# A change to a kernel

A Trainium2 kernel in raw Bass. Each change is traced through the code before it is run; then its result is given, and at the end why.

## The inputs

From the reference program:

~~~python
kernel_name = 'mk_hybrid_d1_jaxref_r4_891d67'
~~~

The reference program's inputs, by name, type and shape:

~~~text
L0_attn_a_x: float32 [8, 512, 256]
L0_attn_a_w_qkv: float32 [256, 3072]
L0_attn_a_w_out: float32 [1024, 256]
L0_attn_a_b_out: float32 [256]
L0_attn_b_w_aq: float32 [256, 8, 128]
L0_attn_b_w_ak: float32 [256, 8, 128]
L0_attn_b_w_av: float32 [256, 8, 128]
L0_attn_b_w_ao: float32 [8, 128, 256]
L0_ffn_norm_w: float32 [256]
L0_ffn_gate_w: float32 [8, 256]
L0_ffn_gate_b: float32 [8]
L0_ffn_mlp1_w: float32 [8, 512, 256]
L0_ffn_mlp1_b: float32 [8, 512]
L0_ffn_mlp2_w: float32 [8, 256, 256]
L0_ffn_mlp2_b: float32 [8, 256]
~~~

## The kernel

This version passes the check below. Parts that the changes do not touch are left out, as marked.

~~~python
from contextlib import ExitStack
import numpy as np
import concourse.bass as bass
from concourse import mybir
F32 = mybir.dt.float32
F32R = mybir.dt.float32r
I32 = mybir.dt.int32
U32 = mybir.dt.uint32
ALU = mybir.AluOpType
ACT = mybir.ActivationFunctionType
AX = mybir.AxisListType.X
NB, N, D = 8, 512, 256
TT = N // 128
NT = NB * TT
NU = NB * 8
E, HID = 8, 256
NS = 2 * NT + E - 1
# ... lines 18 to 21 left out
PARTS = ((0,), (1, 3), (2,))
LIMIT, ALPHA = 7.0, 1.702
EPS = float(np.finfo(np.float32).eps)
K1, L1 = 6, 40
L2 = NS - L1
# ... lines 27 to 37 left out
def program(nc, T):
# ... lines 39 to 43 left out
    with ctx:
        def sb(name, shape, dt=F32, c=ctx):
            return c.enter_context(nc.sbuf_tensor(name, shape, dt))
        bank = [ctx.enter_context(nc.psum_tensor(f"bank{i}", [128, 512], F32)) for i in range(8)]
# ... lines 48 to 52 left out
        w1hD, w1lD = dram("w1hD", [128, E, 1024]), dram("w1lD", [128, E, 1024])
# ... lines 54 to 60 left out
        ident = cst[:, C_ID:C_ID + 128]
# ... lines 62 to 72 left out
        w2 = sb("w2", [128, NT])
# ... lines 74 to 88 left out
        on = sb("on", [128, NSP], F32R)
# ... lines 90 to 109 left out
        d_w1s, p_w1, d_w1o, d_w, d_w2 = (sem(n) for n in ("d_w1s", "p_w1", "d_w1o", "d_w", "d_w2"))
# ... lines 111 to 117 left out
        class Phase:
            def __init__(self, s, nx):
                self.m_x, self.m_qk, self.m_v, self.m_s = (sem(n + s) for n in ("m_x", "m_qk", "m_v", "m_s"))
                self.m_t, self.m_o, self.m_y = (sem(n + s) for n in ("m_t", "m_o", "m_y"))
# ... lines 122 to 141 left out
        def top_two(e, q, piece, bt, lg, v8, i8, if8, dv):
# ... lines 143 to 167 left out
            else:
# ... lines 169 to 173 left out
                e.tensor_tensor(w2[:, g0:g0 + TT], w1[:, g0:g0 + TT], dv[:], ALU.mult).then_inc(q.v_w, 1)
# ... lines 175 to 227 left out
        def gather(e, ph, q, a):
            if a == 0:
                e.wait_ge(r_ls, 4 * ph + 2)
                e.wait_ge(q.d_h, 16 * K1)
                e.wait_ge(q.p_xs, NB - 2)
            if a == L1:
                e.wait_ge(r_ls, 4 * ph + 4)
                e.wait_ge(q.d_h, 16 * NB)
            if a > 3:
                e.wait_ge(f_x, NS * ph + a - 3)
            rows = hD[ph][0:K1 * N] if a < L1 else hD[ph]
            e.indirect_dma_start(Gs[ph][:, a % 4], None, rows, bass.IndirectOffsetOnAxis(
                ap=idx[:, a:a + 1], axis=0)).then_inc(d_g[a % 4], 16)
# ... lines 241 to 345 left out
        def attention_a():
            c = ExitStack()
            def b(name, shape, dt=F32):
                return sb(f"{name}_0", shape, dt, c)
# ... lines 350 to 353 left out
            with c:
# ... lines 355 to 357 left out
                W1h = W1A[:].rearrange("p x k n -> p x (k n)")
# ... lines 359 to 393 left out
                def tensor(e):
                    def turn4(src, kc, out, o=bank[7]):
                        for t in range(TT):
                            i = e.transpose(o[:, t * 128:(t + 1) * 128], src[:, t, kc * 128:(kc + 1) * 128], ident)
# ... lines 398 to 403 left out
                    def proj_qk(u, j):
# ... lines 405 to 421 left out
                        i.then_inc(q.m_qk, 1)
                    def proj_v(g, t):
                        bt, half = divmod(g, 2)
                        c0 = 2048 + half * 512
                        if bt == 0 and t == 0:
                            e.wait_ge(a_whi, SPLIT_AT[4 + half])
                            e.wait_ge(v_wlo, SPLIT_AT[4 + half])
                        if half == 0 and t == 0:
# ... lines 430 to 445 left out
                        o, ts = bank[v_bank(g, t)][:], slice(t * 128, (t + 1) * 128)
# ... lines 447 to 451 left out
                        i.then_inc(q.m_v, 1)
                    def scores(h, t):
# ... lines 454 to 456 left out
                        ts = slice(t * 128, w)
# ... lines 458 to 474 left out
                    def turn_p(h, part):
# ... lines 476 to 482 left out
                        for cc in PARTS[part]:
                            for t in range(cc, TT):
                                i = e.transpose(o[:, at:at + 128],
                                                P[:, h % 3, OFF[t] + cc * 128:OFF[t] + cc * 128 + 128], ident)
                                at += 128
                        i.then_inc(q.m_t, 1)
                    def attend(u):
# ... lines 490 to 503 left out
                        i.then_inc(q.m_o, 1)
                    def outproj(bt, half):
                        if half:
# ... lines 507 to 517 left out
                        if bt == 0 and half == 0:
                            e.wait_ge(d_wo, 16)
                        for t2 in range(2):
                            t = half * 2 + t2
# ... lines 522 to 558 left out
                    for u in range(NU):
                        bt, p = divmod(u, 8)
                        nx = bt + 1 < NB
                        for hl in range(2):
                            h = 2 * u + hl
                            if h + 2 < 2 * NU:
# ... lines 565 to 574 left out
                            if u + 2 + hl < NU:
# ... lines 576 to 605 left out
                def scalar(e):
                    def split(n):
                        cn, kc = SPLIT[n]
                        cs = slice(cn * 512, (cn + 1) * 512)
# ... lines 610 to 613 left out
                        e.copy(Wh[:, kc, cs], OT[:, n % 8]).then_inc(a_whi, 1)
                    def x_high(bt, kc):
                        e.wait_ge(q.m_x, turned(bt, kc))
                        if bt > 1 and kc == 0:
                            e.wait_ge(q.m_qk, 16 * bt - 16)
                            e.wait_ge(q.m_v, 8 * bt - 8)
                        e.copy(xTh[:, bt % 2, kc], x_bank(bt, kc)[:]).then_inc(q.a_xT, 1)
                    def high(u, j):
                        e.wait_ge(q.m_qk, 2 * u + j + 1)
# ... lines 623 to 626 left out
                        for hl in range(2):
                            own = slice(64 * hl, 64 * hl + 64)
                            e.copy((QS, KS)[j][own, u % 2, hl], bank[j][own, :]).then_inc(q.a_q, 1)
                    def exps(h):
# ... lines 631 to 634 left out
                        for t in range(TT):
                            ps = P[:, pb, OFF[t]:OFF[t] + (t + 1) * 128]
                            i = e.activation(ps, ps, ACT.Exp, bias=mn[:, pb, t:t + 1], scale=-1.0,
                                             accum_out=rs[:, pb, t:t + 1])
                        i.then_inc(q.a_exp, 1)
                    def copy_p(h, part):
                        n = flip(h, part)
                        cs = PARTS[part]
                        w = sum((TT - cc) * 128 for cc in cs)
                        e.wait_ge(q.m_t, n + 1)
                        if h > 1 and part == 0:
                            e.wait_ge(q.m_o, h // 2)
                        e.copy(PT[:, h % 2, PTO[cs[0]]:PTO[cs[0]] + w], bank[4 + n % 2][:, 0:w]).then_inc(q.a_pt, 1)
                    def heads(u):
                        e.wait_ge(q.m_o, u + 1)
# ... lines 650 to 667 left out
                    x_high(0, 0)
                    x_high(0, 1)
# ... lines 670 to 680 left out
                    for u in range(NU):
                        bt, p = divmod(u, 8)
                        nx = bt + 1 < NB
                        for hl in range(2):
# ... lines 685 to 692 left out
                            if h + 2 < 2 * NU:
                                exps(h + 2)
                            if u + 2 + hl < NU:
                                high(u + 2 + hl, 1 - hl)
                            if p in (1, 2) and hl == 0 and nx:
                                x_high(bt + 1, p - 1)
# ... lines 699 to 702 left out
                def vector(e):
                    def split(n):
                        cn, kc = SPLIT[n]
                        cs = slice(cn * 512, (cn + 1) * 512)
                        e.wait_ge(a_whi, n + 1)
                        e.tensor_tensor(Wl[:, kc, cs], OT[:, n % 8], Wh[:, kc, cs].bitcast(F32),
# ... lines 709 to 731 left out
                    def gate_in(bt, half):
                        if half == 0:
# ... lines 734 to 739 left out
                        for t in (2 * half, 2 * half + 1):
                            i = e.tensor_scalar(hh[:, t, 1:D], X[:, bt % 3, t, 1:D], mvs[:, 1, t, 0:1], r2[:, t:t + 1],
                                                ALU.subtract, ALU.mult)
                        if half:
                            i.then_inc(q.h_in, 1)
                    def x_low(bt, kc):
                        e.wait_ge(q.a_xT, turned(bt, kc))
                        e.tensor_tensor(xTl[:, bt % 2, kc], x_bank(bt, kc)[:], xTh[:, bt % 2, kc].bitcast(F32),
                                        ALU.subtract).then_inc(q.v_xT, 1)
                    def low(u, j):
                        k = u % 2
                        for hl in range(2):
                            own, other = (slice(64 * i, 64 * i + 64) for i in (hl, 1 - hl))
# ... lines 753 to 756 left out
                    def copy_k(u):
                        if u > 1:
                            e.wait_ge(q.m_s, 6 * u - 6)
                        for hl in range(2):
                            own, other = (slice(64 * i, 64 * i + 64) for i in (hl, 1 - hl))
                            e.wait_ge(q.a_q, 4 * u + 3 + hl)
                            e.tensor_copy(KS[other, u % 2, hl], KS[own, u % 2, hl].bitcast(F32)).then_inc(v_kd, 1)
                    def v_copy(g, t):
                        e.wait_ge(q.m_v, 4 * g + t + 1)
                        if g > 1 and t == 0:
                            e.wait_ge(q.m_o, 4 * g - 4)
                        e.tensor_copy(V[:, g % 2, t], bank[v_bank(g, t)][:]).then_inc(v_v, 1)
                    def maxima(h, t):
# ... lines 770 to 775 left out
                        e.tensor_tensor_reduce(out=P[:, pb, OFF[t]:OFF[t] + w], in0=score(h, t),
                                               in1=tab[:, 512 - w:512], scale=-SLOPES[h % 16], scalar=3e38, op0=ALU.add,
# ... lines 778 to 783 left out
                    def residual(bt, half):
                        k = bt % 3
                        e.wait_ge(q.m_y, 2 * bt + half + 1)
                        e.wait_ge(p_xb, 4 * bt + 4)
                        xh = X[:, k, 2 * half:2 * half + 2]
# ... lines 789 to 866 left out
                    x_low(0, 0)
                    x_low(0, 1)
# ... lines 869 to 892 left out
                    for u in range(NU):
                        bt, p = divmod(u, 8)
                        nx = bt + 1 < NB
                        for hl in range(2):
                            h = 2 * u + hl
                            n = h + 2
                            if n < 2 * NU:
# ... lines 900 to 906 left out
                            if p in (1, 2) and hl and nx:
                                x_low(bt + 1, p - 1)
                            if u + 2 < NU:
# ... lines 910 to 925 left out
                def gpsimd(e):
# ... lines 927 to 939 left out
                    def split_w1(i):
                        k = W1_ORDER[i]
                        raw, H = stage[:].rearrange("p a b -> p (a b)"), W1h[:, k % W1_STAY]
# ... lines 943 to 946 left out
                    def scale(h):
# ... lines 948 to 980 left out
                    scale(0)
                    for u in range(NU):
                        bt, p = divmod(u, 8)
                        scale(2 * u + 1)
                        if u == NU - 1:
                            for a in range(4):
                                gather(e, 0, q, a)
                        else:
                            scale(2 * u + 2)
# ... lines 990 to 1009 left out
                def sync(e):
# ... lines 1011 to 1015 left out
                    def fetch_x(n):
                        e.dma_start(X[:, n % 3], T["x"][n].rearrange("(t p) d -> p t d", p=128)).then_inc(q.d_x[n % 3], 16)
                    fetch_x(0)
                    e.dma_start(cst[:], T["c_cst"]).then_inc(d_cst, 16)
                    e.dma_start(bout[:], T["b_out"].partition_broadcast(128)).then_inc(d_cst, 16)
                    for n in range(12):
                        cn, kc = SPLIT[n]
                        if n == 8:
                            e.dma_start(tab[:], T["tab"][0]).then_inc(d_tab, 16)
                            e.dma_start(nw[:], T["norm_w"]).then_inc(d_gw, 16)
                            e.dma_start(gw[:], T["gate_wT"]).then_inc(d_gw, 16)
                            e.dma_start(gb[:], T["gate_b"].partition_broadcast(128)).then_inc(d_gw, 16)
                            e.dma_start(nw0[:], T["norm_w"][0, 0:1].partition_broadcast(128)).then_inc(d_gw, 16)
                            e.dma_start(gw0[:], T["gate_wT"][0, 0].partition_broadcast(128)).then_inc(d_gw, 16)
                            e.dma_start(WO[:], T["wo"][0]).then_inc(d_wo, 16)
                        if n >= 8:
                            e.wait_ge(v_wlo, n - 7)
                        e.dma_start(OT[:, n % 8], T["qkv"][0][:, kc, cn * 512:(cn + 1) * 512]).then_inc(d_st[n % 8], 16)
                    fetch_x(1)
                    fetch_x(2)
                    e.dma_start(stage[:, 0, 0:48], T["mlp_b"]).then_inc(d_b0, 16)
                    e.wait_ge(p_qs, 4)
                    e.dma_start(first_rows, T["w1"][0, :, 0:512]).then_inc(d_b0, 16)
# ... lines 1039 to 1048 left out
                    for bt in range(NB):
# ... lines 1050 to 1056 left out
                        if bt == 0:
                            e.wait_ge(d_b1, 48)
                            for i, k in enumerate(W1_ORDER):
                                if i:
                                    e.wait_ge(d_w1o, 32 * i)
                                e.dma_start(stage[:].rearrange("p a b -> p (a b)"), T["w1"][:, k]).then_inc(d_w1s, 16)
                                e.dma_start(share[:, 0:512], w0D[k].partition_broadcast(128)).then_inc(d_w1s, 16)
                                e.wait_ge(p_w1, 2 * i + 1)
                                e.dma_start(w1hD[:, k], W1h[:, k % W1_STAY].bitcast(F32)).then_inc(d_w1o, 16)
                                e.wait_ge(p_w1, 2 * i + 2)
                                e.dma_start(w1lD[:, k], stage[:].rearrange("p a b -> p (a b)")).then_inc(d_w1o, 16)
# ... lines 1068 to 1070 left out
                            e.dma_start(w1hD[0:1, :, 0:512], first[0]).then_inc(d_w1o, 16)
                            e.dma_start(w1lD[0:1, :, 0:512], first[1]).then_inc(d_w1o, 16)
                    e.wait_ge(d_w1o, 32 * E + 48)
                    e.wait_ge(q.m_qk, 2 * NU)
                    e.wait_ge(q.m_v, 64)
                    return store, None
            return (tensor, scalar, vector, gpsimd, sync), q
        def attention_b(experts_finals, q_a):
            c = ExitStack()
            def b(name, shape, dt=F32):
                return sb(f"{name}_1", shape, dt, c)
            q = Phase("b", 3)
# ... lines 1083 to 1089 stand in the diff
                xn = b("xn", [128, TT, D])
                P = b("P", [128, 2, WIDE])
                xTh = b("xTh", [128, 2, 512], F32R)
                xTl = b("xTl", [128, 2, 512], F32R)
                rp = b("rp", [128, 2, 2, 512])
                rf = b("rf", [128, 2, 512])
                yg = b("yg", [128, 4, 2, D])
                V = b("V", [128, 2, TT, 512])
                PT = b("PT", [128, 2, WIDE])
                xl = b("xl", [128, TT, D])
                mn, rs, rc = (b(n, [128, 2, 4]) for n in ("mn", "rs", "rc"))
                reach(R2 + 48 * 1024, "gap_1", c)
# ... lines 1102 to 1123 left out
                def tensor(e):
                    def turn4(src, kc, out, o=bank[7]):
                        for t in range(TT):
                            i = e.transpose(o[:, t * 128:(t + 1) * 128], src[:, t, kc * 128:(kc + 1) * 128], ident)
# ... lines 1128 to 1138 left out
                    def proj_qk(u, j):
# ... lines 1140 to 1156 left out
                        i.then_inc(q.m_qk, 1)
                    def proj_v(g, t):
                        bt, half = divmod(g, 2)
                        c0 = 2048 + half * 512
                        if bt == 0 and t == 0:
                            e.wait_ge(a_whi, 12 + SPLIT_AT[4 + half])
                            e.wait_ge(v_wlo, 12 + SPLIT_AT[4 + half])
                        if half == 0 and t == 0:
# ... lines 1165 to 1169 left out
                        o, ts = v_bank(g, t)[:], slice(t * 128, (t + 1) * 128)
# ... lines 1171 to 1175 left out
                        i.then_inc(q.m_v, 1)
                    def proj_v_first(g):
                        for kc, t in ((0, 0), (0, 1), (1, 0), (1, 1), (0, 2), (1, 2), (0, 3), (1, 3)):
# ... lines 1179 to 1185 left out
                            o, ts = v_bank(g, t)[:], slice(t * 128, (t + 1) * 128)
# ... lines 1187 to 1189 left out
                            if kc:
                                i.then_inc(q.m_v, 1)
# ... lines 1192 to 1199 left out
                    def scores(u, t):
                        k = u % 2
                        w = (t + 1) * 128
                        ts = slice(t * 128, w)
                        o = score(u, t)
                        if t == 3:
                            e.wait_ge(q.a_q, 2 * u + 2)
                            e.wait_ge(p_lo, 2 * u + 2)
# ... lines 1208 to 1220 left out
                    def turn_p(u, part):
# ... lines 1222 to 1230 left out
                        for cc in PARTS[part]:
                            for t in range(cc, TT):
                                i = e.transpose(o[:, at:at + 128],
                                                P[:, u % 2, OFF[t] + cc * 128:OFF[t] + cc * 128 + 128], ident)
                                at += 128
                        i.then_inc(q.m_t, 1)
                    def attend(u):
# ... lines 1238 to 1248 left out
                        i.then_inc(q.m_o, 1)
                    def outproj(bt, half):
                        if half:
# ... lines 1252 to 1260 left out
                        if bt == 0 and half == 0:
                            e.wait_ge(d_wo, 32)
                        for t2 in range(2):
                            t = half * 2 + t2
# ... lines 1265 to 1283 left out
                    keep_warm(e, ident, 30)
                    for t in range(TT):
                        e.wait_ge(q.v_xn, t + 1)
                        for kc in range(2):
                            i = e.transpose(bank[7 - 7 * kc][:, t * 128:(t + 1) * 128], xn[:, t, kc * 128:(kc + 1) * 128], ident)
# ... lines 1289 to 1301 left out
                    for u in range(NU):
                        bt, p = divmod(u, 8)
                        nx = bt + 1 < NB
                        if u + 1 < NU:
# ... lines 1306 to 1330 left out
                        if u + 3 < NU:
# ... lines 1332 to 1350 left out
                def scalar(e):
                    def x_high(bt, kc):
                        e.wait_ge(q.m_x, turned(bt, kc))
                        if bt:
                            e.wait_ge(q.m_qk, 16 * bt)
                            e.wait_ge(q.m_v, 8 * bt)
                        e.copy(xTh[:, kc], bank[7 - 7 * kc][:]).then_inc(q.a_xT, 1)
# ... lines 1358 to 1363 left out
                    def v_copy(g, t):
                        e.wait_ge(q.m_v, 4 * g + t + 1)
                        if g > 1 and t == 0:
                            e.wait_ge(q.m_o, 4 * g - 4)
                        e.copy(V[:, g % 2, t], v_bank(g, t)[:]).then_inc(a_v, 1)
                    def exps(u, half):
                        pb = u % 2
                        if half == 0:
# ... lines 1372 to 1374 left out
                        for t in (2 * half, 2 * half + 1):
                            ps = P[:, pb, OFF[t]:OFF[t] + (t + 1) * 128]
                            i = e.activation(ps, ps, ACT.Exp, bias=mn[:, pb, t:t + 1], scale=-1.0,
                                             accum_out=rs[:, pb, t:t + 1])
                        if half:
                            i.then_inc(q.a_exp, 1)
                    def scale(u):
                        e.wait_ge(q.v_rc, u + 1)
                        for t in range(TT):
                            ps = P[:, u % 2, OFF[t]:OFF[t] + (t + 1) * 128]
                            i = e.activation(ps, ps, ACT.Copy, scale=rc[:, u % 2, t:t + 1])
                        i.then_inc(q.n_p, 1)
                    def copy_p(u, part):
                        n = 3 * u + part
                        cs = PARTS[part]
                        w = sum((TT - cc) * 128 for cc in cs)
                        e.wait_ge(q.m_t, n + 1)
                        if u > 1 and part == 0:
                            e.wait_ge(q.m_o, u - 1)
                        e.copy(PT[:, u % 2, PTO[cs[0]]:PTO[cs[0]] + w], bank[4 + n % 2][:, 0:w]).then_inc(q.a_pt, 1)
                    def heads(u):
                        e.wait_ge(q.m_o, u + 1)
# ... lines 1397 to 1399 left out
                    def gate_in(bt):
# ... lines 1401 to 1407 left out
                        for t in range(TT):
                            i = e.activation(hh[:, t, 1:D], xl[:, t, 1:D], ACT.Copy, scale=r2[:, t:t + 1])
# ... lines 1410 to 1415 left out
                    def weigh(bt):
                        e.wait_ge(d_yg, 32 * bt)
                        for t in range(TT):
                            for j in range(2):
                                g = bt * TT + t
                                i = e.activation(yg[:, t, j], yg[:, t, j], ACT.Copy, scale=(w1, w2)[j][:, g:g + 1])
# ... lines 1422 to 1426 left out
                    x_high(0, 0)
                    x_high(0, 1)
# ... lines 1429 to 1436 left out
                    scale(0)
                    for u in range(NU):
# ... lines 1439 to 1441 left out
                        if p == 5 and nx:
                            x_high(bt + 1, 1)
# ... lines 1444 to 1447 left out
                        if u + 2 < NU:
# ... lines 1449 to 1451 left out
                        v = u + 3 < NU and (u + 3) % 4 == 0
                        if v:
                            v_copy((u + 3) // 4, 0)
                        if u + 1 < NU:
# ... lines 1456 to 1458 left out
                        if u + 1 < NU:
# ... lines 1460 to 1463 left out
                        if u + 1 < NU:
                            scale(u + 1)
# ... lines 1466 to 1474 left out
                        if p == 4 and nx:
                            x_high(bt + 1, 0)
                    return gate_in, gate_high, ratio
                def vector(e):
                    def combine(bt, n):
# ... lines 1480 to 1489 left out
                        e.scalar_tensor_tensor(x, yg[:, t, j], (w1, w2)[j][:, g:g + 1], x, ALU.mult,
                                               ALU.add).then_inc(v_cb, 1)
                    def stats(w, bt, t):
                        if bt == 0 and w == 0:
                            e.wait_ge(v_cb, 2 * t + 2)
                        elif t == 0 and w == 0:
                            if bt < 2:
                                e.wait_ge(v_cb, 8 * bt + 8)
                            else:
                                e.wait_ge(p_cb, 8 * bt - 8)
# ... lines 1500 to 1524 left out
                    def x_low(bt, kc):
                        e.wait_ge(q.a_xT, turned(bt, kc))
                        e.tensor_tensor(xTl[:, kc], bank[7 - 7 * kc][:], xTh[:, kc].bitcast(F32),
                                        ALU.subtract).then_inc(q.v_xT, 1)
                    def rope(u, j):
                        o, r = bank[j], rp[:, j]
                        e.wait_ge(q.m_qk, 2 * u + j + 1)
# ... lines 1532 to 1538 left out
                    def maxima(u, t):
# ... lines 1540 to 1543 left out
                        e.tensor_tensor_reduce(out=P[:, pb, OFF[t]:OFF[t] + w], in0=score(u, t),
                                               in1=tab[:, 0, 512 - w:512], scale=-1.0 / 128, scalar=3e38, op0=ALU.add,
# ... lines 1546 to 1551 left out
                    def residual(bt, half):
                        e.wait_ge(q.m_y, 2 * bt + half + 1)
                        xh = X[:, bt % 3, 2 * half:2 * half + 2]
# ... lines 1555 to 1616 left out
                    x_low(0, 0)
                    x_low(0, 1)
# ... lines 1619 to 1626 left out
                    for u in range(NU):
                        bt, p = divmod(u, 8)
                        nx = bt + 1 < NB
                        if u + 1 < NU:
                            for t in (3, 2, 1, 0):
                                maxima(u + 1, t)
                                if p == 5 and nx and t in (2, 0):
                                    x_low(bt + 1, 1 - t // 2)
# ... lines 1635 to 1639 left out
                        if u + 1 < NU and (v or u + 3 >= NU):
                            invert(u + 1)
                        if u + 3 < NU:
# ... lines 1643 to 1651 left out
                def gpsimd(e):
# ... lines 1653 to 1676 left out
                    def combine(bt):
                        e.wait_ge(q.d_x[bt % 3], 16 * (bt // 3) + 16)
                        e.wait_ge(a_yw, bt - 1)
                        for j in range(2):
                            for t in range(TT):
                                x = X[:, bt % 3, t]
                                if j:
                                    e.wait_ge(p_cb, 8 * (bt - 2) + t + 1)
                                e.tensor_tensor(x, x, yg[:, t, j], ALU.add).then_inc(p_cb, 1)
                    def rope(u, j):
                        e.wait_ge(v_rp, 2 * u + j + 1)
                        if u:
                            e.wait_ge(q.a_q, 2 * (u - 1) + j + 1)
                            e.wait_ge(p_lo, 2 * (u - 1) + j + 1)
                        e.tensor_tensor(rf[:, j], rp[:, j, 0], rp[:, j, 1], ALU.add).then_inc(p_rf, 1)
                    def low(u):
                        for j, (H, L) in enumerate(((Qh, Ql), (Kh, Kl))):
# ... lines 1694 to 1696 left out
                            e.tensor_tensor(L[:, u % 2], rf[:, j], H[:, u % 2].bitcast(F32), ALU.subtract).then_inc(p_lo, 1)
# ... lines 1698 to 1708 left out
                    for u in range(NU):
                        bt, p = divmod(u, 8)
                        if u + 2 < NU:
# ... lines 1712 to 1719 left out
                        if u + 3 < NU:
# ... lines 1721 to 1724 left out
                        if u == NU - 1:
                            for a in range(4):
                                gather(e, 1, q, a)
# ... lines 1728 to 1736 left out
                def fetch(e, bt):
# ... lines 1738 to 1744 left out
                    else:
                        e.wait_ge(p_cb, 8 * bt - 16)
# ... lines 1747 to 1752 left out
                def sync(e):
# ... lines 1754 to 1769 left out
                    e.dma_start(tab[:], T["tab"][1]).then_inc(d_tab, 16)
# ... lines 1771 to 1785 left out
        d_br = sem("d_br")
        d_y = [sem(f"d_y{i}") for i in range(4)]
        a_fx, v_fx, f_up, v_gl, a_sg, v_ac = (
            sem(n) for n in ("a_fx", "v_fx", "f_up", "v_gl", "a_sg", "v_ac"))
        f_a, a_at, f_dn, a_y = (sem(n) for n in ("f_a", "a_at", "f_dn", "a_y"))
        d_end, a_fin, v_fin, d_xr = (sem(n) for n in ("d_end", "a_fin", "v_fin", "d_xr"))
        def experts(ph, q):
            c = ExitStack()
            last = ph == 1
            T0 = ph * NS
            BL = NB - 1
            def b(name, shape, dt=F32):
                return sb(f"{name}f_{ph}", shape, dt, c)
            with c:
                def weights():
                    return b("W1l", [128, E, 2, 512], F32R), b("W2", [128, E, 2, D])
                if not last:
                    W1l, W2 = weights()
                    W1h = W1A
# ... lines 1805 to 1811 stand in the diff
                if last:
                    reach(PB + 36 * 1024, "gap_2", c)
                    W1h = b("W1h", [128, E, 2, 512], F32R)
                    reach(PB + 72 * 1024, "gap_3", c)
                    xr = b("xr", [128, NB, TT, D])
                    reach(R2, "gap_4", c)
                    W1l, W2 = weights()
                    rooms = []
                    for w, n in ((W1h, 4), (W1l, 4)):
                        wide = w[:].bitcast(F32).rearrange("p x k n -> p (x k n)")
                        rooms += [wide[:, i * 2048:(i + 1) * 2048] for i in range(n)]
                    rooms = [m.rearrange("p (j t d) -> p j t d", j=2, t=TT) for m in rooms]
                else:
                    assert nc.sbuf_base <= R2
                    Wh, Wl = WhB, WlB
# ... lines 1827 to 1832 stand in the diff
                    e.wait_ge(q.m_x, 2 * NB)
                def tensor(e, late):
                    outproj, gate_turn, gate_logits = late
                    def flip_x(a):
                        o = bank[2]
                        e.wait_ge(d_g[a % 4], 16 * (ph * ((NS + 3 - a % 4) // 4) + a // 4 + 1))
                        if a == 0:
                            e.wait_ge(q.v_mx, (8, 4)[ph] * NU)
                        else:
                            e.wait_ge(v_fx, T0 + a)
                        for kc in range(2):
# ... lines 1844 to 1860 stand in the diff
                            wh = W1h[:, ex, kc].rearrange("p x n -> p (x n)")
                            wl = W1l[:, ex, kc].rearrange("p x n -> p (x n)")
                            e.matmul(o[:], XTh[:, k, kc], wh, start=kc == 0, stop=False)
                            e.matmul(o[:], XTh[:, k, kc], wl, start=False, stop=False)
# ... lines 1865 to 1882 stand in the diff
                        r = e.value_load(etab[0:1, a:a + 1], min_val=0, max_val=E - 1)
                        ex = bass.ds(r, 1)
                        e.matmul(o, on[:, a:a + 1].broadcast_to([128, 128]), BR[:], start=True, stop=False)
                        for kc in range(2):
                            i = e.matmul(o, AT[:, k, kc], W2[:, ex, kc].rearrange("p x n -> p (x n)"), start=False,
                                         stop=kc == 1)
                        i.then_inc(f_dn, 1)
                    flip_x(0)
# ... lines 1891 to 1904 stand in the diff
                        if a == 0:
                            outproj(BL, 1)
                        elif a == 7:
                            gate_turn(BL, 0)
                        elif a == 8:
                            gate_turn(BL, 1)
                        elif a == 9:
                            gate_logits(BL)
                        elif a == 14:
                            e.wait_ge(q.v_lg, NB)
                            rank(e, ph, BL)
                        elif a == 17:
                            e.wait_ge(r_op, 2 * (NB * ph + NB) - 1)
                            tally(e, ph, 1)
                        elif a == 31:
                            pick(e, ph, 1)
                def scalar(e, late):
                    gate_in, gate_high, ratio = late
                    def x_high(a):
                        k = a % 2
                        src = bank[2][:, 0:256].rearrange("p (a b) -> p a b", a=2)
                        e.wait_ge(f_x, T0 + a + 1)
                        if a > 1:
                            e.wait_ge(f_up, T0 + a - 1)
# ... lines 1929 to 1937 stand in the diff
                        e.wait_ge(f_a, T0 + a + 1)
                        if a > 1:
                            e.wait_ge(f_dn, T0 + a - 1)
                        e.copy(AT[:, k], src).then_inc(a_at, 1)
                    def y_copy(a):
                        e.wait_ge(f_dn, T0 + a + 1)
                        if a > 3:
                            e.wait_ge(d_y[a % 4], 16 * (ph * ((NS + 3 - a % 4) // 4) + a // 4))
                        e.copy(Y[:, a % 4], bank[4 + a % 2][:, 0:D]).then_inc(a_y, 1)
                    def split(n):
                        cn, kc = SPLIT[n]
                        cs = slice(cn * 512, (cn + 1) * 512)
                        if n == 0:
                            e.wait_ge(q.m_o, NU)
                            e.wait_ge(q.m_y, 2 * NB)
                        e.wait_ge(d_st[n % 2], 16 * (n // 2) + 48)
                        e.copy(Wh[:, kc, cs], stage[:, n % 2]).then_inc(a_whi, 1)
                    scores_over(e)
                    x_high(0)
                    x_high(1)
# ... lines 1958 to 1973 stand in the diff
                        elif a == 7:
                            gate_high(BL, 0)
                        elif a == 8:
                            gate_high(BL, 1)
                        elif a == 12:
                            ratio(BL)
                    if last:
                        for bt in range(NB):
                            for t in range(TT):
                                g = bt * TT + t
                                if t == 0:
                                    e.wait_ge(d_st[bt], STAGED[bt] + 32)
                                y1 = rooms[bt][:, 1, t]
                                e.activation(y1, y1, ACT.Copy, scale=w2[:, g:g + 1]).then_inc(a_fin, 1)
                def vector(e, late):
                    residual, stats, gather_stats, normal, gate_in, top = late
                    def x_low(a):
                        k = a % 2
                        src = bank[2][:, 0:256].rearrange("p (a b) -> p a b", a=2)
# ... lines 1993 to 1999 stand in the diff
                        e.tensor_scalar(li[:, k], o[:, HID:2 * HID], LIMIT, -LIMIT, ALU.min, ALU.max).then_inc(v_gl, 1)
                        e.wait_ge(v_gl, g0 + 2)
# ... lines 2002 to 2009 stand in the diff
                        cs = slice(cn * 512, (cn + 1) * 512)
                        e.wait_ge(a_whi, 12 + n + 1)
                        e.tensor_tensor(Wl[:, kc, cs], stage[:, n % 2], Wh[:, kc, cs].bitcast(F32),
                                        ALU.subtract).then_inc(v_wlo, 1)
                    def behind(a):
                        if a == 0:
                            residual(BL, 1)
                        elif a == 1:
                            for t in range(TT):
                                stats(1, BL, t)
                            gather_stats(1, BL)
# ... lines 2021 to 2036 left out
                            route(e, q, ph, BL, 3)
                            route(e, q, ph, BL, 4)
                        elif 18 <= a < 18 + LIST_PIECES[1] // 2:
                            listing(e, ph, 1, 2 * (a - 18))
                            listing(e, ph, 1, 2 * (a - 18) + 1)
                        elif a in (32, 33):
                            for piece in range(3):
                                places(e, ph, 1, 3 * (a - 32) + piece)
                    scores_over(e)
                    e.memset(BR[:].bitcast(F32), 0.0).then_inc(v_set, 1)
                    x_low(0)
# ... lines 2048 to 2062 stand in the diff
                            y0, y1 = rooms[bt][:, 0], rooms[bt][:, 1]
                            e.wait_ge(d_xr, 16 * NB)
                            e.wait_ge(d_st[bt], STAGED[bt] + 32)
                            for t in range(TT):
                                g = bt * TT + t
                                e.scalar_tensor_tensor(xr[:, bt, t], y0[:, t], w1[:, g:g + 1], xr[:, bt, t], ALU.mult,
                                                       ALU.add).then_inc(v_fin, 1)
                            e.wait_ge(v_fin, 5 * bt + 4)
                            e.wait_ge(a_fin, TT * bt + TT)
                            e.tensor_tensor(xr[:, bt], xr[:, bt], y1, ALU.add).then_inc(v_fin, 1)
                def gpsimd(e, late):
                    deviation, mean_square, residual = late
                    def scatter(a):
                        e.wait_ge(a_y, T0 + a + 1)
                        e.indirect_dma_start(yD[ph], bass.IndirectOffsetOnAxis(ap=place[:, a:a + 1], axis=0), Y[:, a % 4],
                                             None).then_inc(d_y[a % 4], 16)
                    scores_over(e)
                    for n in range(4):
# ... lines 2081 to 2091 stand in the diff
                            deviation(1, BL)
                            mean_square(BL)
                        elif a == 7:
                            residual(BL)
                        scatter(a)
                def all_chosen(e):
                    for k in range(4):
                        e.wait_ge(d_y[k], 16 * (ph + 1) * ((NS + 3 - k) // 4))
                def sync(e, late):
                    store, store_r = late
                    def flat(w):
                        return w.bitcast(F32).rearrange("p x k n -> p x (k n)")
                    if not last:
                        e.dma_start(flat(W1l[:]), w1lD).then_inc(d_w, 16)
# ... lines 2106 to 2117 stand in the diff
                        e.dma_start(flat(W1h[:, 2:5]), w1hD[:, 2:5]).then_inc(d_w, 16)
                    scores_over(e)
                    e.wait_ge(v_set, ph + 5)
                    for i in range(2):
                        rows = BR[8 * i:8 * i + 8].bitcast(F32)
                        e.dma_start(rows, bD[i:i + 1, E * 512:].rearrange("a (x n) -> (a x) n", x=E)).then_inc(d_br, 16)
                    store(BL)
                    if last:
                        e.wait_ge(q.p_xs, NB)
                        e.wait_ge(q.d_r, 16 * NB)
                        for bt in range(NB):
                            if bt == NB // 2:
                                fetch_ids(e, ph, 1)
                            e.wait_ge(f_up, T0 + (14 + 3 * bt if bt < NB // 2 else 32 + 4 * bt))
                            e.dma_start(xr[:, bt], rDv[1][bt]).then_inc(d_xr, 16)
                    else:
                        e.wait_ge(q.m_lg, NB)
                        for n in range(12):
# ... lines 2136 to 2140 left out
                            e.dma_start(stage[:, n % 2], T["qkv"][1][:, kc, cn * 512:(cn + 1) * 512]).then_inc(d_st[n % 2], 16)
                        e.dma_start(WO[:], T["wo"][1]).then_inc(d_wo, 16)
                    if last:
                        all_chosen(e)
                        e.wait_ge(f_up, T0 + NS)
                        e.wait_ge(f_dn, T0 + NS)
# ... lines 2147 to 2149 left out
                        outv = T["out"].rearrange("b (t p) d -> b p t d", p=128)
# ... lines 2151 to 2154 left out
                finals = [(f_dn, T0 + NS), (a_y, T0 + NS), (v_ac, T0 + NS), (v_wlo, 24), (d_wo, 32)]
                finals += [(d_y[k], 16 * (ph + 1) * ((NS + 3 - k) // 4)) for k in range(4)]
# ... lines 2157 to 2193 left out
def constants():
# ... lines 2195 to 2214 left out
    half = 64
    dims = np.arange(half, dtype=f)
    freq = np.power(f(10000.0), -dims / f(half)).astype(f)
    rad = np.arange(N, dtype=f)[:, None] * freq[None, :]
    cos, sin = np.cos(rad).astype(f).T, np.sin(rad).astype(f).T
# ... lines 2220 to 2224 left out
def kernel(**inputs):
# ... lines 2226 to 2240 left out
    arrays["norm_w"] = _np.ascontiguousarray(g["ffn_norm_w"].reshape(2, 128).T)
    arrays["gate_wT"] = rows(_np.ascontiguousarray(g["ffn_gate_w"].T))
    arrays["gate_b"] = g["ffn_gate_b"]
    m1 = g["ffn_mlp1_w"].reshape(E, HID, 2, D).transpose(0, 2, 1, 3).reshape(E, 2 * HID, 2, 128)
    arrays["w1"] = _np.ascontiguousarray(m1.transpose(3, 0, 2, 1).reshape(128, E, 4 * HID))
    m2 = g["ffn_mlp2_w"].reshape(E, D, 2, 128)
    arrays["w2"] = _np.ascontiguousarray(m2.transpose(3, 0, 2, 1))
    b1 = g["ffn_mlp1_b"].reshape(E, HID, 2).transpose(0, 2, 1).reshape(-1)
# ... lines 2249 to 2262 left out
~~~

## The check

Each version is built for the chip and then run in the instruction-level simulator with its race detector on. The run must end, and the outputs must be finite and agree with the reference within bounds. A version can fail by a data race, a semaphore race, a deadlock, NaN or inf, wrong values, a read of memory that it has not written, or a refusal by the build. The simulator fills memory that was never written with NaN and refuses most reads of bytes that still belong to an earlier tile.

## Change 1, to the kernel above

~~~diff
--- before.py
+++ after.py
@@ -1083,7 +1083,7 @@
             a_v, v_rp, p_rf, p_lo = sem("a_v"), sem("v_rp"), sem("p_rf"), sem("p_lo")
             d_tab, d_yg, v_cb = sem("d_tabb"), sem("d_yg"), sem("v_cb")
             a_yw, p_cb = sem("a_yw"), sem("p_cb")
-            q.p_lo = p_lo
+            q.p_lo, q.p_cb = p_lo, p_cb
             with c:
                 Qh, Ql, Kh, Kl = (b(f"q{i}", [128, 2, 512], F32R) for i in range(4))
                 tab = b("tab", [128, 3, 512])
@@ -1805,7 +1805,7 @@
                     reach(PB + 80 * 1024, "gap_6", c)
                 XTh = b("XTh", [128, 2, 2, 128], F32R)
                 XTl = b("XTl", [128, 2, 2, 128], F32R)
-                gl, li, sg, ac = (b(n, [128, 2, HID]) for n in ("gl", "li", "sg", "ac"))
+                gl, li, sg, ac = (b(n, [128, 3, HID]) for n in ("gl", "li", "sg", "ac"))
                 AT = b("AT", [128, 2, 2, 128])
                 Y = b("Y", [128, 4, D])
                 BR = b("BR", [128, D], F32R)
@@ -1827,6 +1827,8 @@
                 reach(q.spare, f"gap_7{ph}", c)
                 G = b("G", [128, 4, D])
                 Gs.append(G)
+                def up_bank(a):
+                    return bank[(0, 1, 6)[a % 3]]
                 def scores_over(e):
                     e.wait_ge(q.m_s, (6, 3)[ph] * NU)
                     e.wait_ge(q.v_mx, (8, 4)[ph] * NU)
@@ -1844,17 +1846,16 @@
                             i = e.transpose(o[:, kc * 128:(kc + 1) * 128], G[:, a % 4, kc * 128:(kc + 1) * 128], ident)
                         i.then_inc(f_x, 1)
                     def up(a):
-                        k, o = a % 2, bank[a % 2]
+                        k, o = a % 2, up_bank(a)
                         if a == 0:
                             e.wait_ge(r_et, 2 * ph + 1)
                             e.wait_ge(p_w1, 2 * E)
-                            e.wait_ge(d_w, (32, 96)[ph])
-                            e.wait_ge(d_br, 32 * ph + 32)
+                            e.wait_ge(d_w, (32, 192)[ph])
                         if a == L1:
                             e.wait_ge(r_et, 2 * ph + 2)
                         e.wait_ge(v_fx, T0 + a + 1)
-                        if a > 1:
-                            e.wait_ge(v_gl, 3 * (T0 + a - 2) + 2)
+                        if a > 2:
+                            e.wait_ge(v_gl, 3 * (T0 + a - 3) + 2)
                         r = e.value_load(etab[0:1, a:a + 1], min_val=0, max_val=E - 1)
                         ex = bass.ds(r, 1)
                         for kc in range(2):
@@ -1865,18 +1866,19 @@
                             i = e.matmul(o[:], XTl[:, k, kc], wh, start=False, stop=kc == 1)
                         i.then_inc(f_up, 1)
                     def flip_a(a):
-                        k, o = a % 2, bank[3]
+                        o = bank[3]
                         e.wait_ge(v_ac, T0 + a + 1)
                         if a:
                             e.wait_ge(a_at, T0 + a)
                         for kc in range(2):
-                            i = e.transpose(o[:, kc * 128:(kc + 1) * 128], ac[:, k, kc * 128:(kc + 1) * 128], ident)
+                            i = e.transpose(o[:, kc * 128:(kc + 1) * 128], ac[:, a % 3, kc * 128:(kc + 1) * 128], ident)
                         i.then_inc(f_a, 1)
                     def down(a):
                         k, o = a % 2, bank[4 + a % 2][:, 0:D]
                         if a == 0:
-                            e.wait_ge(d_w2, 16 * ph + 16)
+                            e.wait_ge(d_w2, (16, 112)[ph])
                             e.wait_ge(q.a_pt, (6, 3)[ph] * NU)
+                            e.wait_ge(d_br, 32 * ph + 32)
                         e.wait_ge(a_at, T0 + a + 1)
                         if a > 1:
                             e.wait_ge(a_y, T0 + a - 1)
@@ -1891,14 +1893,16 @@
                     flip_x(1)
                     up(0)
                     up(1)
+                    flip_x(2)
                     outproj(BL, 0)
-                    flip_x(2)
+                    up(2)
+                    flip_x(3)
                     flip_a(0)
                     for a in range(NS):
+                        if a + 4 < NS:
+                            flip_x(a + 4)
                         if a + 3 < NS:
-                            flip_x(a + 3)
-                        if a + 2 < NS:
-                            up(a + 2)
+                            up(a + 3)
                         if a + 1 < NS:
                             flip_a(a + 1)
                         down(a)
@@ -1929,9 +1933,9 @@
                         e.copy(XTh[:, k], src).then_inc(a_fx, 1)
                     def gate(a):
                         e.wait_ge(v_gl, 3 * (T0 + a) + 1)
-                        if a > 1:
-                            e.wait_ge(v_ac, T0 + a - 1)
-                        e.activation(sg[:, a % 2], gl[:, a % 2], ACT.Sigmoid, scale=ALPHA).then_inc(a_sg, 1)
+                        if a > 2:
+                            e.wait_ge(v_ac, T0 + a - 2)
+                        e.activation(sg[:, a % 3], gl[:, a % 3], ACT.Sigmoid, scale=ALPHA).then_inc(a_sg, 1)
                     def turned(a):
                         k = a % 2
                         src = bank[3][:, 0:256].rearrange("p (a b) -> p a b", a=2)
@@ -1958,16 +1962,18 @@
                     gate(0)
                     gate(1)
                     x_high(2)
+                    gate(2)
+                    x_high(3)
                     turned(0)
                     for a in range(NS):
-                        if a + 3 < NS:
-                            x_high(a + 3)
+                        if a + 4 < NS:
+                            x_high(a + 4)
                         if a % 4 == 2 and a > 17 and a // 4 <= 15 and not last:
                             split(a // 4 - 4)
                         if a + 1 < NS:
                             turned(a + 1)
-                        if a + 2 < NS:
-                            gate(a + 2)
+                        if a + 3 < NS:
+                            gate(a + 3)
                         y_copy(a)
                         if a == 4 and last:
                             gate_in(BL)
@@ -1993,7 +1999,7 @@
                         e.wait_ge(a_fx, T0 + a + 1)
                         e.tensor_tensor(XTl[:, k], src, XTh[:, k].bitcast(F32), ALU.subtract).then_inc(v_fx, 1)
                     def act(a):
-                        k, o = a % 2, bank[a % 2]
+                        k, o = a % 3, up_bank(a)
                         g0 = 3 * (T0 + a)
                         e.wait_ge(f_up, T0 + a + 1)
                         e.tensor_scalar(gl[:, k], o[:, 0:HID], LIMIT, None, ALU.min).then_inc(v_gl, 1)
@@ -2002,8 +2008,8 @@
                         e.scalar_tensor_tensor(li[:, k], li[:, k], 1.0, gl[:, k], ALU.add, ALU.mult).then_inc(v_gl, 1)
                         e.wait_ge(v_gl, g0 + 3)
                         e.wait_ge(a_sg, T0 + a + 1)
-                        if a > 1:
-                            e.wait_ge(f_a, T0 + a - 1)
+                        if a > 2:
+                            e.wait_ge(f_a, T0 + a - 2)
                         e.tensor_tensor(ac[:, k], li[:, k], sg[:, k], ALU.mult).then_inc(v_ac, 1)
                     def split(n):
                         cn, kc = SPLIT[n]
@@ -2048,15 +2054,17 @@
                     x_low(1)
                     act(0)
                     act(1)
+                    x_low(2)
                     residual(BL, 0)
-                    x_low(2)
+                    act(2)
+                    x_low(3)
                     for a in range(NS):
                         if a % 4 == 2 and a > 17 and a // 4 <= 15 and not last:
                             split(a // 4 - 4)
+                        if a + 4 < NS:
+                            x_low(a + 4)
                         if a + 3 < NS:
-                            x_low(a + 3)
-                        if a + 2 < NS:
-                            act(a + 2)
+                            act(a + 3)
                         behind(a)
                     if last:
                         for bt in range(NB):
@@ -2081,11 +2089,12 @@
                         put_ids(e, ph, BL - 1, n)
                     gather(e, ph, q, 4)
                     gather(e, ph, q, 5)
+                    gather(e, ph, q, 6)
                     for n in range(4, 8):
                         put_ids(e, ph, BL - 1, n)
                     for a in range(NS):
-                        if a + 6 < NS:
-                            gather(e, ph, q, a + 6)
+                        if a + 7 < NS:
+                            gather(e, ph, q, a + 7)
                         if 16 <= a < 28 and a % 3 != 0:
                             put_ids(e, ph, BL, (a - 16) - (a - 16 + 1) // 3)
                         if a == 2:
@@ -2106,12 +2115,20 @@
                         e.dma_start(flat(W1h[:, W1_STAY:E]), w1hD[:, W1_STAY:E]).then_inc(d_w, 16)
                         e.dma_start(W2[:], T["w2"]).then_inc(d_w2, 16)
                     else:
-                        e.wait_ge(q.m_qk, 2 * NU)
-                        e.dma_start(flat(W1l[:]), w1lD).then_inc(d_w, 16)
-                        e.dma_start(W2[:], T["w2"]).then_inc(d_w2, 16)
-                        for x in ((0, 2), (5, 8)):
-                            x = slice(*x)
-                            e.dma_start(flat(W1h[:, x]), w1hD[:, x]).then_inc(d_w, 16)
+                        e.wait_ge(q.m_v, 8 * NB)
+                        e.dma_start(flat(W1l[:, 2:6:3]), w1lD[:, 2:6:3]).then_inc(d_w, 16)
+                        for x in (0, 6):
+                            e.dma_start(W2[:, x:x + 2], T["w2"][:, x:x + 2]).then_inc(d_w2, 16)
+                        e.wait_ge(q.p_cb, 8 * (NB - 2))
+                        e.dma_start(flat(W1h[:, 5:8]), w1hD[:, 5:8]).then_inc(d_w, 16)
+                        for half, units in ((0, NU - 4), (1, NU)):
+                            cs = slice(512 * half, 512 * half + 512)
+                            e.wait_ge(q.m_qk, 2 * units)
+                            for x in (0, 3, 6):
+                                e.dma_start(W1l[:, x:x + 2, half].bitcast(F32), w1lD[:, x:x + 2, cs]).then_inc(d_w, 16)
+                            for x in (2 + half, 4 + half):
+                                e.dma_start(W2[:, x], T["w2"][:, x]).then_inc(d_w2, 16)
+                        e.dma_start(flat(W1h[:, 0:2]), w1hD[:, 0:2]).then_inc(d_w, 16)
                         store_r(BL - 1)
                         e.wait_ge(q.a_q, 2 * NU)
                         e.wait_ge(q.p_lo, 2 * NU)
~~~

### Trace

**Step 1, the hunks in order.**
- `q.p_cb` is exported from attention b, beside `q.p_lo`.
- `gl, li, sg, ac` go from 2 to 3 slots, so the expert buffers grow by 4 KiB.
- `up_bank(a)` picks banks 0, 1, 6. `up` waits `d_w` at 192, drops `d_br`, and waits `v_gl` three steps back.
- `flip_a` reads `ac[:, a % 3]`. `down` waits `d_w2` at 112 and now `d_br`.
- Tensor, scalar and vector run one step further ahead (`flip_x(a + 4)`, `up(a + 3)`, `gate(a + 3)`, `act(a + 3)`). Gpsimd gathers `a + 7`.
- The phase-1 loads on sync are cut into pieces with earlier waits: `q.m_v`, `q.p_cb`, and `q.m_qk` at two values.

**Step 2, do the counts meet the constants?** Phase 0 leaves `d_w` at 32 and `d_w2` at 16. In phase 1, `d_w` gets 16 (`W1l[:, 2:6:3]`), 16 (`W1h[:, 5:8]`), 2 x 3 x 16 = 96, 16 (`W1h[:, 0:2]`) and 16 (`W1h[:, 2:5]`): 32 + 160 = 192. `d_w2` gets 2 x 16 + 2 x 2 x 16 = 96, so 112. Both are full totals, which fits the Trainium skill's DMA page: only the full count shows that the data has landed.

**Step 3, is each weight loaded once?** `W1l` gets experts 2 and 5 whole, and 0, 1, 3, 4, 6, 7 in two halves. `W2` gets 0, 1, 6, 7, then 2, 4, then 3, 5. `W1h` gets 5-7, 0-1, 2-4. Shapes agree: `W1l[:, x:x + 2, half]` is [128, 2, 512], as is `w1lD[:, x:x + 2, cs]`; `W2[:, x]` is [128, 2, 256] on both sides. Coverage is complete.

**Step 4, pipeline order: can it deadlock?** Start: `up(2)` needs `v_fx` at 3, from `x_low(2)`, which now stands before `residual(BL, 0)`; that needs `outproj(BL, 0)`, which stands before `up(2)`. `flip_x(3)` also needs `v_fx` at 3. Trip 0: `flip_x(4)` needs `x_low(3)`, issued before the vector loop; `up(3)` needs `v_gl` at 2, from `act(0)`. Trip 20: `act(23)` needs `f_a` at 21 (relative), which is `flip_a(20)` of tensor trip 19; `x_high(24)` needs `f_up` at 23, which is `up(22)` of trip 19. Last trips: the guards `a + 4 < NS` and `a + 3 < NS` stop the work at index NS - 1. No cycle is visible.

**Step 5, slot reuse.** `act(3)` rewrites `gl[:, 0]` and `li[:, 0]`. Their readers are `gate(0)` and the earlier vector multiplies; `act(0)` itself waited for `a_sg` and its own `v_gl` before finishing, and `act(3)` starts on `f_up` at 4, from `up(3)`, which waited only for `v_gl` at 2. The final read of `li[:, 0]` by `act(0)` is three vector ops groups earlier on the same engine, with `act(1)` and `act(2)` between. `ac[:, 0]` is guarded by `f_a` at 1, and `sg[:, 0]` by `v_ac` at 1. Gather `a + 7` waits `f_x` at `a + 4`, met by `flip_x(a + 3)` of trip a - 1.

**Step 6, bank 6.** `up(2)` writes it after `outproj(BL, 0)`, and later trips overlap `outproj(BL, 1)`, `gate_turn`, `rank`, `tally` and `pick`. Their banks stand in left-out lines, so nothing is concluded.

**Step 7, BR.** Its first reader on the PE is `down`, through `BR[:]`; `up` does not touch it. Moving the `d_br` wait to `down(0)` keeps it ahead of the read. The small expert buffers now take 2 + 2 + 12 + 2 + 4 + 1 = 23 KiB, below the `reach(PB + 36 * 1024, ...)`. The added top KiB falls on `xn`, whose transposes `scores_over` waits out by `e.wait_ge(q.m_x, 2 * NB)`.

**Step 8, what the early W1l and W2 loads overwrite.** They lie at R2 to R2 + 48 KiB. Taking `Wh` and `Wl` of 24 KiB each there, with columns Q, K, V per `kc` (their allocation is left out), `W1l[2]` and `W1l[5]` are V columns of `Wh`, `W2[0:2]` and `W2[6:8]` V columns of `Wl`. `m_v` at 64 closes those. The halves fall on Q/K columns 0-511 and 512-1023; `m_qk` at 2(NU - 4) closes the units 0-3 of the last batch. These fit.

**Step 9, what the early W1h[5:8] load overwrites.** `W1h` starts at PB + 36 KiB, 4 KiB per expert, so 5-7 are PB + 56 to PB + 68. Attention b, in printed order from PB (the base itself is unseen): Q/K 0-16, `tab` 16-22, `xn` 22-26, `P` 26-36 (WIDE = 1280, from ten 128-blocks), `xTh` 36-40, `xTl` 40-44, `rp` 44-52, `rf` 52-56, `yg` 56-64, `V` 64-80. The other waits agree with it: `W1h[2:5]` on `rp`/`rf` follows `a_q` and `p_lo`, `W1h[0:2]` on `xTh`/`xTl` follows `m_qk` at 128.

So `W1h[:, 5:8]` covers `yg` and also 64-68, which is `V[:, 0, 0:2]`. The `p_cb` wait releases `yg`. What releases `V[:, 0]`?

**Step 10, follow V.** `v_copy` waits `q.m_o` at `4 * g - 4`, so group g serves units 4g to 4g + 3. Slot 0 last holds g = 14, read by `attend(56)` to `attend(59)`. The projection of g = 15 is tied to `(u + 3) % 4 == 0` with `v_copy((u + 3) // 4, 0)`, that is u = 57, and it must come early enough for `attend(60)`. So `m_v` reaches 64 around u = 57, with `attend(58)` and `attend(59)` still to come. `p_cb` at 48 was met before batch 7 began, since `stats` waits it at `8 * bt - 8` = 48.

Between the `m_v` wait and the W1h DMA there are only DMA starts, which do not wait for completion. Before the change, `e.wait_ge(q.m_qk, 2 * NU)` stood first: the QK projection of unit 63 is issued at about u = 60 (`u + 3 < NU`), after `attend(59)` in the PE's program order. That wait now stands below this load.

**Step 11, could another wait close it?** A bound of `m_o` at 60 or more is needed; no printed wait on sync gives it ahead of `flat(W1h[:, 5:8])`. Left-out sync lines of attention b might delay the queue, yet a store of batch 6 would not cover unit 59.

**Step 12, weighing.** The pipeline and the counts hold. The fault to expect is the DMA of `w1hD[:, 5:8]` writing `V[:, 0, 0:2]` while `attend(58)` and `attend(59)` still read it, with nothing ordering the two. The race detector should report that before wrong values are compared. The remaining doubt is the unseen base and the left-out sync lines.

Verdict before the run: it fails with a data race (chance of passing: 21 in 100).

### Result

The version failed with a data race.

~~~text
RaceCondition: Single-core race (core 0)
WRITE(W1hf_1) without proper synchronization with prior op READ(V_1) which is PE instruction #8487, but this WRITE is only synchronized with PE instructions through #8473. The current op is SDMA packets on HWDGE queue of SP (qSPDynamicHW) engines 0,1,2,3,4,5,6,7,8,9,10,11,12,13,14,15 (#155 on engine 0).
Prior Instruction I-14986 :  PE Matmult wait:S[a_ob]>=57 out=[dt.float32@bank6_set:[[512, 128], [1, 512]]] in=[dt.float32@PT_1_set+1280:[[2560, 128], [1, 512]], dt.float32@V_1_set+128:[[4096, 128], [1, 128]]] start_tensor_calc=True stop_tensor_calc=False tile_size=(128, 128) tile_position=(0, 0) 
Current Instruction I-37407 :  SP DMACopy wait:S[p_cb]>=48 out=[dt.float32@W1hf_1_set+5120:[[8192, 128], [1, 3072]]] in=[dt.float32@w1hD_set+5120:[[8192, 128], [1, 3072]]] queue=qSPDynamicHW mode=Copy oob_is_err=True cce_op=AluOpType.bypass single_packet=False ant_dge_precooked=True  update:S[d_w]+=16
~~~

## Trying a fix

Steps 9 to 12 found it: `W1hf_1_set+5120` is `W1h[:, 5:8]`, guarded only by `p_cb` at 48. Offset 128 in `V_1` is slot 0, read by `attend(57)`. A repair must wait for `attend(59)`, so `m_o` at `NU - 4`, leaving the early load in place.

~~~diff
--- before.py
+++ after.py
@@ -2121,4 +2121,5 @@
                             e.dma_start(W2[:, x:x + 2], T["w2"][:, x:x + 2]).then_inc(d_w2, 16)
                         e.wait_ge(q.p_cb, 8 * (NB - 2))
+                        e.wait_ge(q.m_o, NU - 4)
                         e.dma_start(flat(W1h[:, 5:8]), w1hD[:, 5:8]).then_inc(d_w, 16)
                         for half, units in ((0, NU - 4), (1, NU)):
~~~

`m_o` rises once per unit, so 60 follows the last read of `V[:, 0]`, and through those reads the copies that filled it. The tensor engine raises it in order, so later increments bring no semaphore race. The wait comes likely no later than the old `m_qk` at 128, so a deadlock is unlikely. The main risk is a hidden fault in the phase-1 experts, such as bank 6, which rests on left-out lines. Chance of passing: 80 in 100.

The patched version passed the check.

The run confirms that `e.wait_ge(q.m_o, NU - 4)` cures the fault; no chip ran the patched version. "guarded only by `p_cb` at 48" is false: `q.m_v` at 64 stood earlier too. That the reads vouch for the copies that filled `V[:, 0]` is a guess at left-out lines of `attend`, and that the wait comes no later than the old `m_qk` at 128 rests on the left-out order of the PE's loop. Overlap is given up: experts 5 and 6, which lie on `yg`, and the loads of `half` 0 also wait for unit 59.

## Why change 1 failed

A write into reused SBUF must be ordered after the last uses of the bytes under it, in every buffer that it touches. `q.m_v` shows that the V projections are done, not that V has been read. In the original kernel `e.wait_ge(q.m_qk, 2 * NU)` stood ahead of this load, and likely covered those reads through the PE's program order.

A run on a chip can go wrong too: the Trainium skill's architecture page calls unsynchronised access to the same memory a real hazard, and early weights in V would give wrong attention.

The trace in hindsight. The trace's verdict was right, by the right cause. Steps 9 and 10 decided it.

Step 10 is false in "there are only DMA starts": `e.wait_ge(q.p_cb, 8 * (NB - 2))` also stands between. Steps 10 and 12 name `attend(58)` and `attend(59)`; the reported read is already unit 57's, so the exposure began at least one unit earlier. Step 5 is false in "waited only for `v_gl` at 2": `up(3)` also waits for `v_fx` at 4.

Steps 8, 9 and 10 rested on left-out lines for the base, `Wh`/`Wl` and the PE order. The failing run settles the V overlap and that no unseen sync line closes it. The patched version keeps the three-deep pipeline and bank 6, and passes with them.

To carry over. When a DMA into reused SBUF is moved ahead of a wait, lay its whole byte range over the former buffers and require, for each buffer touched, an order after the last reads and writes of the overlapped bytes. A wait on the buffer's producer or on a neighbour's release serves only where it gives that order.
